# A change to a kernel

A Trainium2 kernel in raw Bass. Each change is traced through the code before it is run; then its result is given, and at the end why.

## The inputs

The reference program's inputs, by name, type and shape:

~~~text
L0_attn_x: float32 [4, 1024, 128]
L0_attn_conv_w: float32 [3, 128]
L0_attn_W_bc: float32 [128, 32]
L0_attn_b_bc: float32 [32]
L0_attn_W_dt: float32 [128, 8]
L0_attn_b_dt: float32 [8]
L0_attn_W_dtp: float32 [8, 128]
L0_attn_b_dtp: float32 [128]
L0_attn_A_log: float32 [128, 16]
L0_attn_Dcoeff: float32 [128]
L0_ffn_w_gate: float32 [352, 128]
L0_ffn_w_up: float32 [352, 128]
L0_ffn_w_down: float32 [128, 352]
~~~

## The kernel

This version passes the check below. Parts that the changes do not touch are left out, as marked.

~~~python
import concourse.bass as bass
from concourse import mybir
from contextlib import ExitStack
fp32 = mybir.dt.float32
bf16 = mybir.dt.bfloat16
u16 = mybir.dt.uint16
ALU = mybir.AluOpType
ACT = mybir.ActivationFunctionType
AX = mybir.AxisListType
BATCH, LENGTH, D = 4, 1024, 128
N = 16
RANK = 8
INNER = 352
UNIT = 512
UNITS = BATCH * LENGTH // UNIT
TILES = UNIT // 128
STATES = 4
E = 128 // STATES
QUADS = D // E
SETS = N // STATES
GROUPS = SETS * QUADS
# ... lines 22 to 24 left out
PAIRS = GROUPS // 2
SET_PAIRS = QUADS // 2
DECAYS = 3
# ... lines 28 to 32 left out
PRODUCTS = 2 * SET_PAIRS
ODD_STATES = 4
X1 = 3
EXPONENT, MAGIC = 0x7F80, 1.5 * 2.0 ** 22
TIE_DOWN = 1.0 - 2.0 ** -23
CODE_SCALE = TIE_DOWN * TIE_DOWN
HIDDEN_SCALE = 2.0
AT = {
    "pe x": 0, "pe conv": (1, 2), "pe z": 4, "pe B": (11, 15, 3, 7), "pe C": (7, 8, 9, 10),
    "pe sum": (7, 11, 15, 2), "pe r": 3, "pe xq": 13, "pe tiles": 14, "pe hq": 3, "pe down": (6, 7),
    "act x": 1, "act tanh": 3, "act abs": 5, "act log": 6, "act C": (8, 9, 10, 11),
    "act r": 3, "act r variance": 4, "act x1": 6, "act xq": 13, "act tiles": 14, "act hq": 4,
    "act variance": 8, "act y": 11,
    "dve u": 4, "dve dt": 8, "dve dtx": 8, "dve tiles": 15,
    "dve x quant": {0: (7, False), 1: (7, False), 2: (8, True), 4: (10, True), 5: (10, False)},
# ... lines 48 to 53 stand in the diff
POOL_NORM, POOL_CODES = 1, 2
PREP_MM, PREP_EVAC = 3 + SETS, 1 + SETS
def blocked(t):
    return t.rearrange("p (b k) -> p b k", k=BLOCK)
def spread_out(t):
    return t.rearrange("p (b a) -> p b a", a=1).broadcast_to([t.shape[0], t.shape[1], BLOCK])
class Unit:
    def __init__(self, first):
        self.first = first
    def at(self, each, more=0):
        return self.first * each + more
# ... lines 65 to 72 left out
def later(s, a, k, ahead, p):
    k += ahead
    unit, k, p = (s, k, p) if k < GROUPS else (a, k - GROUPS, 1 - p)
    return (unit, k, p) if unit is not None else None
class Order:
    def __init__(self, engine, semaphore, per_unit):
        self.engine, self.semaphore, self.per_unit = engine, semaphore, per_unit
    def unit(self, u):
        self.u, self.n = u, 0
    def mark(self, instruction):
        self.n += 1
        return instruction.then_inc(self.semaphore, 1)
    def need(self, n=None):
        self.engine.wait_ge(self.semaphore, self.u.at(self.per_unit, self.n if n is None else n))
def over(t, n):
    return t.rearrange("p (a t) -> p a t", a=1).broadcast_to([t.shape[0], n, t.shape[1]])
def build(nc, x, conv_w, w_bc, b_bc, w_dt, b_dt, w_dtp, b_dtp, a_log, dcoeff, w_gate, w_up, w_down, out):
# ... lines 90 to 93 left out
    with ctx:
        ctx.enter_context(nc.allow_non_contiguous_dma(reason="small weights by column; one row of x per unit"))
        def sb(name, shape, dt=fp32):
# ... lines 97 to 99 left out
        def sem(name):
            return ctx.enter_context(nc.semaphore(name))
        ident = sb("ident", [128, 128])
        gather = sb("gather", [128, E])
# ... lines 104 to 122 left out
        center = sb("center", [128, 128])
        WCOLS = 2 * 3 * D + INNER
        gate_t = sb("gate_t", [128, INNER])
        up_t = sb("up_t", [128, INNER])
# ... lines 127 to 135 left out
        c_rep = [sb(f"c_rep{h}", [128, SETS, UNIT]) for h in range(2)]
        db = [sb(f"db{j}", [128, QUADS, UNIT]) for j in range(DB)]
        states = [sb("states0", [128, GROUPS, UNIT]), sb("states1", [128, ODD_STATES, UNIT])]
        product = sb("product", [128, PRODUCTS, 2, UNIT])
        wdt_t, wdtp = (states[1][0:RANK, 3, i * D:(i + 1) * D] for i in range(2))
        r_feat = sb("r_feat", [128, UNIT])
        norm_bufs = [(sb(f"var{n}", [128, TILES]), sb(f"var_eps{n}", [128, TILES]), sb(f"rstd{n}", [128, TILES]))
                     for n in range(2)]
        x1 = [sb(f"x1_{h}", [128, TILES, D]) for h in range(X1)]
        xq = sb("xq", [128, TILES, D])
        xq_t = sb("xq_t", [128, UNIT])
        gate_tanh = sb("gate_tanh", [128, 2, INNER])
        hidden = sb("hidden", [128, TILES, INNER])
        hq = sb("hq", [128, TILES, INNER])
        hq_t = sb("hq_t", [128, 3, UNIT])
        squares = [t.rearrange("p (q d) -> p q d", q=TILES) for t in (r_feat[:], hq_t[:, 0, :])]
# ... lines 152 to 159 left out
        qx = quant_buffers("qx", TILES * D)
        qh = quant_buffers("qh", TILES * INNER)
        def flat(t):
            return t.rearrange("p q d -> p (q d)")
# ... lines 164 to 172 left out
        tail_q = [Quant([tail_blocks[:, i, n, :] for n in range(3)],
                        [tail_norm[:, i], tail_magic[:, i, 0:INNER // 2].bitcast(bf16)])
                  for i in range(TILES)]
        ps_decay = [pb(f"ps_decay{j}", [128, UNIT]) for j in range(DECAYS)]
        ps_b = pb("ps_b", [128, UNIT])
        ps_y = pb("ps_y", [128, UNIT])
# ... lines 179 to 185 stand in the diff
        alog_in = sem("alog_in")
        w_in = sem("w_in")
        masks = sem("masks")
        taps_ready = sem("taps_ready")
# ... lines 190 to 200 left out
        prep_evac = sem("prep_evac")
# ... lines 202 to 207 left out
        dtx_done = sem("dtx_done")
        dt_in = [sem(f"dt_in{c}") for c in range(QUADS)]
        b_mm = sem("b_mm")
        decay_done = sem("decay_done")
# ... lines 212 to 217 stand in the diff
        gate_mm = sem("gate_mm")
        up_mm = sem("up_mm")
        var_done = [sem(f"var_done{n}") for n in range(2)]
        norm_order = [sem(f"norm_order{n}") for n in range(2)]
        rstd_done = [sem(f"rstd_done{n}") for n in range(2)]
        x1_done = sem("x1_done")
        x_inv_done = sem("x_inv_done")
        x_norm_done = sem("x_norm_done")
        x_magic_done = sem("x_magic_done")
        x_code_order = sem("x_code_order")
        x_code_done = sem("x_code_done")
        xq_done = sem("xq_done")
        xq_evac = sem("xq_evac")
        tanh_g_done = sem("tanh_g_done")
        silu_done = sem("silu_done")
        hidden_done = sem("hidden_done")
        quant_order = sem("quant_order")
        h_inv_done = sem("h_inv_done")
        h_norm_done = sem("h_norm_done")
        h_magic_done = sem("h_magic_done")
        h_code_order = sem("h_code_order")
        h_code_done = sem("h_code_done")
        hq_done = sem("hq_done")
        down_mm = sem("down_mm")
        hq_evac = sem("hq_evac")
        y_done = sem("y_done")
        stored = [sem(f"stored{h}") for h in range(2)]
# ... lines 245 to 250 stand in the diff
        tail_evac = sem("tail_evac")
        tail_down_mm = sem("tail_down_mm")
        block = ctx.enter_context(nc.Block())
        @block.sync
        def _(sp):
            def load(a, o):
                unit = a.at(1)
# ... lines 258 to 261 left out
            def load_halo(a, o):
                row = a.at(UNIT, -1 if o else UNIT)
                if a.beyond(2):
                    sp.wait_ge(sum_done, a.at(SETS, 1 - 2 * SETS))
# ... lines 266 to 274 left out
            ):
                sp.dma_start(dst, src).then_inc(z_in, 16)
# ... lines 277 to 279 left out
            ):
                sp.dma_start(dst, src).then_inc(vec_in, 16)
            channels = a_log.rearrange("(c a e) k -> c a e k", c=QUADS, a=1)
            for c in range(QUADS):
                sp.dma_start(alog[:, c, :], channels[c].broadcast_to([STATES, E, N])).then_inc(alog_in, 16)
# ... lines 285 to 290 left out
            sp.dma_start(wraw[:, 6 * D:6 * D + INNER], w_down).then_inc(w_in, 16)
# ... lines 292 to 298 left out
            def store(h, o):
                unit = h.at(1)
# ... lines 301 to 318 left out
        def _(act):
# ... lines 320 to 322 left out
            def decay(s, k, p):
# ... lines 324 to 328 left out
                nc.scalar.activation(ps_decay[BANK_OF[k]][:], dt_rep[p][:, c, 0, :], ACT.Exp,
                                     scale=aneg[:, c, m:m + 1]).then_inc(decay_done, 1)
# ... lines 331 to 348 left out
            def setup_weights(slot):
                if slot == 2:
                    act.wait_ge(wt_ready, 1)
                    nc.scalar.activation(gate_t[:], ps_f1[:, 0:INNER], ACT.Copy, scale=CODE_SCALE).then_inc(wt_taken, 1)
                    act.wait_ge(wt_ready, 2)
                    nc.scalar.activation(up_t[:], ps_f2[:, 0:INNER], ACT.Copy, scale=CODE_SCALE).then_inc(wt_taken, 1)
                if slot == 4:
                    act.wait_ge(wt_ready, 3)
                    for j, (_, rows) in enumerate(CHUNKS):
                        nc.scalar.activation(down_t[0:rows, j, :], ps_f1[0:rows, j * D:(j + 1) * D], ACT.Copy,
                                             scale=CODE_SCALE / HIDDEN_SCALE).then_inc(wt_taken, 1)
            def prep(a, o, slot):
                if slot == AT["act x"]:
                    act.wait_ge(prep_mm, a.at(PREP_MM, 1))
                    if a.beyond(2):
                        act.wait_ge(sum_done, a.at(SETS, 1 - 2 * SETS))
                    nc.scalar.activation(x_feat[o][:, 1:UNIT + 1], ps_prep[:], ACT.Copy).then_inc(prep_evac, 1)
                if slot == AT["act tanh"]:
# ... lines 367 to 369 left out
                    nc.scalar.activation(tanh_c[:], ps_prep[:], ACT.Tanh).then_inc(tanh_done, 1)
                if slot == AT["act abs"]:
# ... lines 372 to 378 left out
                    nc.scalar.activation(z_log[:], z_log[:], ACT.Exp, scale=-1.0).then_inc(z_evac, 1)
# ... lines 380 to 382 left out
                if slot in AT["act C"]:
                    m = AT["act C"].index(slot)
                    act.wait_ge(prep_mm, a.at(PREP_MM, 4 + m))
                    if m == 0 and a.beyond(2):
                        act.wait_ge(product_done, a.at(PAIRS, -PAIRS))
                    nc.scalar.activation(c_rep[o][:, m, :], ps_prep[:], ACT.Identity,
                                         bias=bbc_rep[:, 1, m:m + 1]).then_inc(prep_evac, 1)
            def variance(u, n, tile):
                if u.beyond(1):
                    act.wait_ge(rstd_done[n], u.at(1))
                for i in range(TILES):
# ... lines 394 to 402 stand in the diff
                if slot == AT["act r"]:
                    act.wait_ge(sum_done, f.at(SETS, SETS))
                    nc.scalar.activation(r_feat[:], ps_y[:], ACT.Copy).then_inc(res_done, 1)
                if slot == AT["act x1"]:
                    act.wait_ge(rstd_done[0], f.at(1, 1))
                    if f.beyond(X1):
                        act.wait_ge(down_mm, f.at(4, 4 - 4 * X1))
                    for i in range(TILES):
                        last = nc.scalar.activation(x1[f.first % X1][:, i, :], r_tile(i), ACT.Copy,
                                                    scale=norm_bufs[0][2][:, i:i + 1])
# ... lines 413 to 425 stand in the diff
                    if slot == AT["act hq"] + j:
                        rows = CHUNKS[j][1]
                        act.wait_ge(down_mm, h.at(4, 1 + j))
                        nc.scalar.activation(hq_t[0:rows, j, :], bank[0:rows, :], ACT.Copy).then_inc(hq_evac, 1)
                if slot == AT["act variance"]:
                    act.wait_ge(down_mm, h.at(4, 4))
                    variance(h, 1, lambda i: bank[:, i * D:(i + 1) * D])
                if slot == AT["act y"]:
                    normalised(h, o, lambda i: bank[:, i * D:(i + 1) * D])
            def normalised(h, o, tile):
                act.wait_ge(rstd_done[1], h.at(1, 1))
# ... lines 437 to 441 left out
                last.then_inc(y_done, 1)
            def step(a, s, f, g, h, p):
                for k in range(GROUPS):
# ... lines 445 to 452 left out
                    if f is not None:
                        gate(f, k)
                    if g is not None:
                        gate(g, k + GROUPS)
                    if h is not None:
                        down(h, 1 - p, k, ps_f2)
# ... lines 459 to 492 stand in the diff
        def _(pool):
            nc.gpsimd.memset(ident[:], 0.0).then_inc(masks, 1)
            pool.wait_ge(masks, 1)
            nc.gpsimd.affine_select(out=ident[:], in_=ident[:], compare_op=ALU.not_equal, fill=1.0, base=0,
# ... lines 497 to 501 left out
            order_x, order_h = Order(pool, x_code_order, POOL_CODES), Order(pool, h_code_order, POOL_CODES)
            def times_c(s, j, p):
                pool.wait_ge(scan_done, s.at(GROUPS, 2 * j + 2))
                if j == 0:
                    pool.wait_ge(prep_evac, s.at(PREP_EVAC, PREP_EVAC))
                if j % SET_PAIRS == 0 and (s.beyond(1) or j >= PRODUCTS):
                    pool.wait_ge(sum_done, s.at(SETS, (j - PRODUCTS) // SET_PAIRS + 1))
# ... lines 509 to 514 stand in the diff
                orders[n].unit(u)
                orders[n].mark(nc.gpsimd.tensor_tensor(var_eps[:], var[:], eps[:], ALU.add))
                orders[n].need()
                nc.gpsimd.tensor_tensor(rstd[:], var_eps[:], power[:], ALU.pow).then_inc(rstd_done[n], 1)
            def code_sum(order, u, b, width, magic_done):
                order.unit(u)
                pool.wait_ge(magic_done, u.at(1, 1))
                order.mark(nc.gpsimd.tensor_tensor(b.norm[:, 0:width], b.norm[:, 0:width], b.magic[:, 0:width], ALU.add))
            def code_sub(order, b, width):
# ... lines 524 to 530 stand in the diff
                    pool.wait_ge(x_inv_done, f.at(1, 1))
# ... lines 532 to 548 stand in the diff
                                            spread_out(qh.inv[:]), ALU.mult).then_inc(h_norm_done, 1)
                if slot == AT["pool h sum"]:
                    code_sum(order_h, g, qh, TILES * INNER, h_magic_done)
                if slot == AT["pool h codes"]:
# ... lines 553 to 559 stand in the diff
                        pool.wait_ge(down_mm, g.at(4, -1))
                    nc.gpsimd.tensor_tensor(blocked(flat(hq[:])), blocked(qh.norm[:]),
                                            spread_out(qh.scale[:]), ALU.mult).then_inc(hq_done, 1)
# ... lines 563 to 570 stand in the diff
                    if f is not None:
                        gate(f, k)
# ... lines 573 to 593 stand in the diff
                    dequantise(i - 1)
                dequantise(TILES - 1)
                norm(g, 1)
                pool.wait_ge(y_done, f.at(1))
                norm(f, 1)
            run(step, tail)
        @block.vector
        def _(dve):
            setup = Order(dve, setup_order, 0)
            order_p = Order(dve, prep_order, DVE_PREP)
            order_g = Order(dve, gate_order, DVE_GATE)
            order_q = Order(dve, quant_order, DVE_QUANT)
# ... lines 606 to 629 left out
            nc.vector.tensor_scalar(skip_diag[:], ident[:], dskip1[:], None, ALU.mult).then_inc(selectors, 1)
            def quant_op(n, src, dst, b, width, twice=1.0):
                blocks = width // BLOCK
                magic, norm = b.magic[:, 0:width], b.norm[:, 0:width]
                if n == 0:
                    return nc.vector.tensor_reduce(out=b.amax[:, 0:blocks], in_=blocked(src), axis=AX.X,
                                                   op=ALU.max, apply_absolute_value=True)
                if n == 1:
                    return nc.vector.tensor_scalar(b.scale[:, 0:blocks], b.amax[:, 0:blocks], 1.0 / (6.0 * TIE_DOWN),
                                                   1e-12 * twice, ALU.mult, ALU.max)
                if n == 2:
                    return nc.vector.reciprocal(b.inv[:, 0:blocks], b.scale[:, 0:blocks])
                if n == 3:
                    return nc.vector.tensor_tensor(blocked(norm), blocked(src), spread_out(b.inv[:, 0:blocks]),
                                                   ALU.mult)
                if n == 4:
                    high = norm.bitcast(u16).rearrange("p (w two) -> p w two", two=2)[:, :, 1]
                    return nc.vector.tensor_scalar(magic.bitcast(u16), high, EXPONENT, None, ALU.bitwise_and)
                if n == 5:
                    return nc.vector.tensor_scalar(magic, magic, 1.0, MAGIC, ALU.max, ALU.mult)
                if n == 6:
                    return nc.vector.tensor_tensor(norm, norm, magic, ALU.add)
                if n == 7:
                    return nc.vector.tensor_tensor(norm, norm, magic, ALU.subtract)
                return nc.vector.tensor_tensor(blocked(dst), blocked(norm), spread_out(b.scale[:, 0:blocks]),
                                               ALU.mult)
# ... lines 656 to 665 left out
            def times_b(s, m, p):
                dve.wait_ge(b_mm, s.at(SETS, m + 1))
# ... lines 668 to 670 left out
                if s.beyond(1) or m >= DB:
                    dve.wait_ge(scan_done, s.at(GROUPS, QUADS * (m - DB + 1)))
                nc.vector.scalar_tensor_tensor(
                    out=db[m % DB][:], in0=over(ps_b[:], QUADS), scalar=bbc_rep[:, 0, m:m + 1], in1=dt_rep[p][:, :, 1, :],
                    op0=ALU.add, op1=ALU.mult).then_inc(db_done, 1)
            def scan(s, k, p):
                ring = states[p].shape[1]
                if p == 1 and k >= ring:
                    dve.wait_ge(product_done, s.at(PAIRS, (k - ring) // 2 + 1))
                elif s.beyond(2):
                    dve.wait_ge(product_done, s.at(PAIRS, (k - ring - GROUPS) // 2 + 1))
                dve.wait_ge(decay_done, s.at(GROUPS, k + 1))
                dve.wait_ge(db_done, s.at(SETS, k // QUADS + 1))
                nc.vector.tensor_tensor_scan(
# ... lines 685 to 687 left out
                    op0=ALU.mult, op1=ALU.add).then_inc(scan_done, 1)
            def prep(a, o, slot):
                if slot == AT["dve dtx"]:
                    order_p.need()
                    assert order_p.n == DVE_PREP
                    nc.vector.tensor_tensor(dtx[:, 1, :], dtx[:, 0, :], x_feat[o][:, 1:UNIT + 1],
                                            ALU.mult).then_inc(dtx_done, 1)
            def u_of(a, o):
                dve.wait_ge(tanh_done, a.at(1, 1))
                if a.beyond(2):
                    dve.wait_ge(b_mm, a.at(SETS, -SETS))
                nc.vector.scalar_tensor_tensor(
                    out=u_feat[o][:], in0=tanh_c[:], scalar=1.0, in1=ps_prep[:],
                    op0=ALU.add, op1=ALU.mult).then_inc(u_done, 1)
            def dt(a, o):
                dve.wait_ge(log_done, a.at(1, 1))
                if a.beyond(1):
                    for c in range(QUADS):
# ... lines 706 to 712 stand in the diff
                        order_g.unit(f)
                        dve.wait_ge(x1_done, f.at(1, 1))
                        if f.beyond(1):
                            dve.wait_ge(xq_done, f.at(1))
                    elif n == 4:
                        dve.wait_ge(x_norm_done, f.at(1, 1))
                    else:
                        order_g.need()
                    last = quant_op(n, src, None, qx, TILES * D)
                    if n == 2:
                        last.then_inc(x_inv_done, 1)
# ... lines 724 to 734 stand in the diff
                    i = slot - AT["dve tiles"]
                    if i == 0 and f.beyond(1):
# ... lines 737 to 749 stand in the diff
                        dve.wait_ge(hidden_done, g.at(TILES, TILES))
                        if g.beyond(1):
                            dve.wait_ge(hq_done, g.at(1))
                    elif n == 4:
                        dve.wait_ge(h_norm_done, g.at(1, 1))
                    else:
                        order_q.need()
                    last = quant_op(n, flat(hidden[:]), None, qh, TILES * INNER, HIDDEN_SCALE)
                    if n == 2:
                        last.then_inc(h_inv_done, 1)
# ... lines 760 to 770 stand in the diff
                for k in range(GROUPS):
                    at = later(s, a, k, LEAD, p) if (k + LEAD) % QUADS == 0 else None
                    if at:
                        times_b(at[0], at[1] // QUADS, at[2])
                    if k == AT["dve u"] and a is not None:
# ... lines 776 to 778 left out
                    if k == AT["dve dt"] and a is not None:
                        dt(a, 1 - p)
                    for early in (True, False):
                        if not early and s is not None:
                            scan(s, k, p)
# ... lines 784 to 789 stand in the diff
                        prep(a, 1 - p, k)
            def tail(f, g, h, p):
                def in_step(place):
                    slot, early = place
                    return 2 * slot + (not early)
# ... lines 795 to 808 stand in the diff
                    elif n == 0:
                        dve.wait_ge(hidden_done, f.at(TILES, i + 1))
                    else:
                        order_t.need(needed)
# ... lines 813 to 826 stand in the diff
                        a = op(0, i, None)
                    if i:
                        b = op(5, i - 1, b)
# ... lines 830 to 840 stand in the diff
            pe.wait_ge(masks, 2)
            def setup(slot):
                if slot == 1:
                    pe.wait_ge(taps_ready, 1)
                if slot == 3:
                    pe.wait_ge(z_in, 16 * 4)
                    nc.tensor.matmul(ps_f1[:, 0:D], wdt_t, wdtp, start=True, stop=True)
                    nc.tensor.matmul(ps_f1[:, D:D + 1], wdtp, bdt[:], start=True, stop=True).then_inc(z_weights, 1)
# ... lines 849 to 866 left out
            def sum_states(s, m, p):
                if m == 0 and s.beyond(1):
                    pe.wait_ge(res_done, s.at(1))
                pe.wait_ge(product_done, s.at(PAIRS, (m + 1) * SET_PAIRS))
                if m == 0:
                    for c in range(QUADS):
                        nc.tensor.matmul(ps_y[c * E:(c + 1) * E, :], skip_diag[:, c * E:(c + 1) * E],
                                         x_feat[p][:, 1:UNIT + 1], start=True, stop=False)
                for c in range(QUADS):
                    last = nc.tensor.matmul(ps_y[c * E:(c + 1) * E, :], gather[:],
                                            product[:, (m * SET_PAIRS + c // 2) % PRODUCTS, c % 2, :],
                                            start=False, stop=(m == SETS - 1))
                last.then_inc(sum_done, 1)
# ... lines 880 to 914 left out
            def gate(f, slot):
# ... lines 916 to 947 left out
            def project(bank, columns, x1_tile, hq_chunk):
                nc.tensor.matmul(bank[:, columns], ident[:], x1_tile, start=True, stop=False)
                for j, (_, rows) in enumerate(CHUNKS):
                    last = nc.tensor.matmul(bank[:, columns], hq_chunk(j, rows), down_t[0:rows, j, :],
                                            start=False, stop=(j == 2))
                return last
            def down(h, slot, bank, bank_free=None):
                for j, (start, rows) in enumerate(CHUNKS):
                    if slot == AT["pe hq"] + j:
                        if j == 0:
                            pe.wait_ge(hq_done, h.at(1, 1))
                            if bank_free is not None:
                                pe.wait_ge(*bank_free)
                        else:
                            pe.wait_ge(hq_evac, h.at(3, j))
                        for i in range(TILES):
                            last = nc.tensor.transpose(bank[0:rows, i * 128:(i + 1) * 128],
                                                       hq[:, i, start:start + rows], ident[:])
                        last.then_inc(down_mm, 1)
                if slot in AT["pe down"]:
                    n = AT["pe down"].index(slot)
                    each = TILES // len(AT["pe down"])
                    if n == 0:
                        pe.wait_ge(hq_evac, h.at(3, 3))
                    for i in range(n * each, (n + 1) * each):
                        last = project(bank, slice(i * D, (i + 1) * D), x1[h.first % X1][:, i, :],
                                       lambda j, rows: hq_t[0:rows, j, i * 128:(i + 1) * 128])
                    if i == TILES - 1:
                        last.then_inc(down_mm, 1)
            def step(a, s, f, g, h, p):
                for k in range(GROUPS):
# ... lines 979 to 992 left out
                    if g is not None:
                        gate(g, k + GROUPS)
                    if f is not None:
                        gate(f, k)
                    if h is not None:
                        down(h, k, ps_f2, (hidden_done, g.at(TILES, TILES)))
# ... lines 999 to 1024 stand in the diff
                    last.then_inc(tail_turned, 1)
# ... lines 1026 to 1036 stand in the diff
                    down(g, slot, ps_b)
                for i in range(1, TILES):
                    turn(i)
                    project_tile(i - 1)
# ... lines 1041 to 1059 left out
~~~

## The check

Each version is built for the chip and then run in the instruction-level simulator with its race detector on. The run must end, and the outputs must be finite and agree with the reference within bounds. A version can fail by a data race, a semaphore race, a deadlock, NaN or inf, wrong values, a read of memory that it has not written, or a refusal by the build. The simulator fills memory that was never written with NaN and refuses most reads of bytes that still belong to an earlier tile.

## Change 1, to the kernel above

~~~diff
--- before.py
+++ after.py
@@ -48,6 +48,7 @@
     "dve h quant": {0: (3, False), 1: (3, False), 2: (4, False), 4: (9, True), 5: (9, False)},
     "pool r norm": 4, "pool x norm": 8, "pool xq": 10, "pool h norm": 6, "pool norm": 8,
     "pool h sum": 12, "pool h codes": 14, "pool hq": GROUPS,
+    "dve h codes at the end": {10: 6, 12: 7},
 }
 DVE_PREP, DVE_GATE, DVE_QUANT = 1, 3, 3
 ACT_PREP = 1
@@ -179,7 +180,7 @@
         ps_prep = pb("ps_prep", [128, UNIT])
         ps_f1 = pb("ps_f1", [128, 512])
         ps_f2 = pb("ps_f2", [128, 512])
-        tail_banks = (ps_decay[2], ps_y, ps_f1, ps_f2)
+        tail_gate = ((ps_f1, ps_f2), (ps_decay[2], ps_y))
         taps_in = sem("taps_in")
         z_in = sem("z_in")
         vec_in = sem("vec_in")
@@ -212,6 +213,7 @@
         db_done = sem("db_done")
         scan_done = sem("scan_done")
         product_done = sem("product_done")
+        last_product = sem("last_product")
         sum_done = sem("sum_done")
         res_done = sem("res_done")
         gate_order = sem("gate_order")
@@ -245,6 +247,8 @@
         tail_order = sem("tail_order")
         tail_inv_done = sem("tail_inv_done")
         tail_norm_done = sem("tail_norm_done")
+        tail_magic_done = sem("tail_magic_done")
+        tail_sum_done = sem("tail_sum_done")
         tail_code_done = sem("tail_code_done")
         tail_hq_done = sem("tail_hq_done")
         tail_turned = sem("tail_turned")
@@ -394,9 +398,9 @@
                     last = nc.scalar.activation(squares[n][:, i], tile(i), ACT.Square, scale=D ** -0.5,
                                                 accum_out=norm_bufs[n][0][:, i:i + 1])
                 last.then_inc(var_done[n], 1)
-            def r_tile(i):
-                return ps_f1[:, i * D:(i + 1) * D]
-            def gate(f, slot):
+            def gate(f, slot, bank=ps_f1):
+                def r_tile(i):
+                    return bank[:, i * D:(i + 1) * D]
                 if slot == AT["act r variance"]:
                     act.wait_ge(gate_mm, f.at(2 + TILES, 1))
                     variance(f, 0, r_tile)
@@ -413,13 +417,13 @@
                     last.then_inc(x1_done, 1)
                 if slot == AT["act xq"]:
                     act.wait_ge(gate_mm, f.at(2 + TILES, 2))
-                    nc.scalar.activation(xq_t[:], ps_f1[:], ACT.Copy).then_inc(xq_evac, 1)
+                    nc.scalar.activation(xq_t[:], bank[:], ACT.Copy).then_inc(xq_evac, 1)
                 if 0 <= slot - AT["act tiles"] < TILES:
                     i = slot - AT["act tiles"]
                     act.wait_ge(gate_mm, f.at(2 + TILES, 3 + i))
                     if f.beyond(1) or i >= 2:
                         act.wait_ge(silu_done, f.at(TILES, i - 1))
-                    nc.scalar.activation(gate_tanh[:, i % 2, :], ps_f1[:, 0:INNER], ACT.Tanh,
+                    nc.scalar.activation(gate_tanh[:, i % 2, :], bank[:, 0:INNER], ACT.Tanh,
                                          scale=0.5).then_inc(tanh_g_done, 1)
             def down(h, o, slot, bank):
                 for j in range(len(CHUNKS)):
@@ -459,34 +463,40 @@
                     if a is not None:
                         prep(a, 1 - p, k)
             def tail(f, g, h, p):
-                for slot in range(GROUPS, AT["act tiles"] + TILES):
-                    gate(g, slot)
+                gate(g, AT["act tiles"] + 2, ps_b)
                 gate(f, AT["act r"])
+                gate(g, AT["act tiles"] + 3)
+                gate(f, AT["act r variance"], ps_decay[0])
                 for j in range(2):
                     down(h, p, AT["act hq"] + j, ps_prep)
-                gate(f, AT["act r variance"])
+                gate(f, AT["act x1"], ps_decay[0])
                 down(h, p, AT["act hq"] + 2, ps_prep)
-                gate(f, AT["act x1"])
                 down(h, p, AT["act variance"], ps_prep)
-                gate(f, AT["act xq"])
+                gate(f, AT["act xq"], ps_decay[1])
                 down(h, p, AT["act y"], ps_prep)
-                for slot in range(AT["act tiles"], AT["act tiles"] + TILES):
-                    gate(f, slot)
-                for j in range(3):
-                    down(g, 1 - p, AT["act hq"] + j, ps_b)
                 for i in range(TILES):
+                    gate(f, AT["act tiles"] + i, tail_gate[i % 2][0])
+                def turned(i):
                     act.wait_ge(tail_turned, i + 1)
                     bank, rows = ps_decay[i % 2], CHUNKS[2][1]
                     nc.scalar.activation(tail_hq_t[:, i, 0:256], bank[:, 0:256], ACT.Copy).then_inc(tail_evac, 1)
                     nc.scalar.activation(tail_hq_t[0:rows, i, 256:384], bank[0:rows, 256:384],
                                          ACT.Copy).then_inc(tail_evac, 1)
-                    if i == 1:
-                        down(g, 1 - p, AT["act variance"], ps_b)
+                for j in range(3):
+                    down(g, 1 - p, AT["act hq"] + j, ps_b)
+                turned(0)
+                down(g, 1 - p, AT["act variance"], ps_b)
+                for i in range(1, TILES):
+                    turned(i)
                 down(g, 1 - p, AT["act y"], ps_b)
                 def tail_tile(i):
-                    return tail_banks[i][:, 0:D]
-                act.wait_ge(tail_down_mm, TILES)
-                variance(f, 1, tail_tile)
+                    return ps_prep[:, i * D:(i + 1) * D]
+                act.wait_ge(rstd_done[1], f.at(1))
+                for i in range(TILES):
+                    act.wait_ge(tail_down_mm, i + 1)
+                    last = nc.scalar.activation(squares[1][:, i], tail_tile(i), ACT.Square, scale=D ** -0.5,
+                                                accum_out=norm_bufs[1][0][:, i:i + 1])
+                last.then_inc(var_done[1], 1)
                 normalised(f, p, tail_tile)
             run(step, tail)
         @block.gpsimd
@@ -509,6 +519,15 @@
                 first = 2 * j % states[p].shape[1]
                 nc.gpsimd.tensor_tensor(product[:, j % PRODUCTS], states[p][:, first:first + 2, :],
                                         over(c_rep[p][:, j // SET_PAIRS, :], 2), ALU.mult).then_inc(product_done, 1)
+            def last_times_c(s, p):
+                j = PAIRS - 1
+                pool.wait_ge(sum_done, s.at(SETS, (j - PRODUCTS) // SET_PAIRS + 1))
+                for i in range(2):
+                    k = 2 * j + i
+                    pool.wait_ge(scan_done, s.at(GROUPS, k + 1))
+                    one = nc.gpsimd.tensor_tensor(product[:, j % PRODUCTS, i], states[p][:, k % states[p].shape[1], :],
+                                                  c_rep[p][:, j // SET_PAIRS, :], ALU.mult)
+                    one.then_inc(product_done if i else last_product, 1)
             def norm(u, n):
                 var, var_eps, rstd = norm_bufs[n]
                 pool.wait_ge(var_done[n], u.at(1, 1))
@@ -524,7 +543,7 @@
                 order.need()
                 order.mark(nc.gpsimd.tensor_tensor(b.norm[:, 0:width], b.norm[:, 0:width], b.magic[:, 0:width],
                                                    ALU.subtract))
-            def gate(f, slot, coded=False):
+            def gate(f, slot):
                 if slot == AT["pool r norm"]:
                     norm(f, 0)
                 if slot == AT["pool x norm"]:
@@ -532,17 +551,14 @@
                     nc.gpsimd.tensor_tensor(blocked(qx.norm[:]), blocked(flat(x1[f.first % X1][:])),
                                             spread_out(qx.inv[:]), ALU.mult).then_inc(x_norm_done, 1)
                 if slot == AT["pool xq"]:
-                    if coded:
-                        pool.wait_ge(x_code_done, 1)
-                    else:
-                        code_sum(order_x, f, qx, TILES * D, x_magic_done)
-                        code_sub(order_x, qx, TILES * D)
-                        order_x.need()
+                    code_sum(order_x, f, qx, TILES * D, x_magic_done)
+                    code_sub(order_x, qx, TILES * D)
+                    order_x.need()
                     if f.beyond(1):
                         pool.wait_ge(gate_mm, f.at(2 + TILES, 2 - 2 - TILES))
                     nc.gpsimd.tensor_tensor(blocked(flat(xq[:])), blocked(qx.norm[:]),
                                             spread_out(qx.scale[:]), ALU.mult).then_inc(xq_done, 1)
-            def quant(g, slot, coded=False):
+            def quant(g, slot, coded=0):
                 if slot == AT["pool h norm"]:
                     pool.wait_ge(h_inv_done, g.at(1, 1))
                     nc.gpsimd.tensor_tensor(blocked(qh.norm[:]), blocked(flat(hidden[:])),
@@ -553,7 +569,7 @@
                     code_sub(order_h, qh, TILES * INNER)
                 if slot == AT["pool hq"]:
                     if coded:
-                        pool.wait_ge(h_code_done, 1)
+                        pool.wait_ge(h_code_done, coded)
                     else:
                         order_h.need()
                     if g.beyond(1):
@@ -563,8 +579,11 @@
             def step(a, s, f, g, h, p):
                 for k in range(GROUPS):
                     if s is not None and k % 2:
-                        times_c(s, k // 2, p)
-                    if g is not None:
+                        if k == GROUPS - 1 and s.first == UNITS - 1:
+                            last_times_c(s, p)
+                        else:
+                            times_c(s, k // 2, p)
+                    if g is not None and not (a is None and k >= AT["pool h sum"]):
                         quant(g, k)
                     if h is not None:
                         quant(h, k + GROUPS)
@@ -573,21 +592,23 @@
                     if h is not None and k == AT["pool norm"]:
                         norm(h, 1)
             def tail(f, g, h, p):
-                quant(h, AT["pool hq"])
+                quant(h, AT["pool hq"], 1)
                 norm(f, 0)
+                pool.wait_ge(x_magic_done, UNITS)
                 quant(g, AT["pool h norm"])
-                gate(f, AT["pool x norm"])
-                gate(f, AT["pool xq"], True)
                 norm(h, 1)
                 def normalise(i):
                     pool.wait_ge(tail_inv_done, i + 1)
                     nc.gpsimd.tensor_tensor(blocked(tail_norm[:, i]), blocked(hidden[:, i, :]),
                                             spread_out(tail_q[i].inv), ALU.mult).then_inc(tail_norm_done, 1)
                 def dequantise(i):
+                    pool.wait_ge(tail_sum_done, i + 1)
+                    nc.gpsimd.tensor_tensor(tail_q[i].norm, tail_q[i].norm, tail_q[i].magic,
+                                            ALU.subtract).then_inc(tail_code_done, 1)
                     pool.wait_ge(tail_code_done, i + 1)
                     nc.gpsimd.tensor_tensor(blocked(tail_hq[:, i]), blocked(tail_norm[:, i]),
                                             spread_out(tail_q[i].scale), ALU.mult).then_inc(tail_hq_done, 1)
-                quant(g, AT["pool hq"], True)
+                quant(g, AT["pool hq"], 2)
                 normalise(0)
                 for i in range(1, TILES):
                     normalise(i)
@@ -706,7 +727,7 @@
                         dve.wait_ge(dt_in[c], a.at(16 * STATES))
                 order_p.unit(a)
                 order_p.mark(nc.vector.tensor_tensor(dtx[:, 0, :], z_relu[:], z_log[:], ALU.add))
-            def gate(f, slot, early, coded=False):
+            def gate(f, slot, early, banks=(ps_f1, ps_f2)):
                 src = flat(x1[f.first % X1][:])
                 for n in [n for n, place in AT["dve x quant"].items() if place == (slot, early)]:
                     if n == 0:
@@ -724,11 +745,6 @@
                     elif n == 5:
                         last.then_inc(x_magic_done, 1)
                         assert order_g.n == DVE_GATE, order_g.n
-                        if coded:
-                            dve.wait_ge(x_magic_done, f.at(1, 1))
-                            order_g.mark(quant_op(6, src, None, qx, TILES * D))
-                            order_g.need()
-                            quant_op(7, src, None, qx, TILES * D).then_inc(x_code_done, 1)
                     else:
                         order_g.mark(last)
                 if 0 <= slot - AT["dve tiles"] < TILES and not early:
@@ -737,13 +753,20 @@
                         dve.wait_ge(h_norm_done, f.at(1))
                     dve.wait_ge(tanh_g_done, f.at(TILES, i + 1))
                     nc.vector.scalar_tensor_tensor(
-                        out=hidden[:, i, :], in0=gate_tanh[:, i % 2, :], scalar=1.0, in1=ps_f1[:, 0:INNER],
+                        out=hidden[:, i, :], in0=gate_tanh[:, i % 2, :], scalar=1.0, in1=banks[0][:, 0:INNER],
                         op0=ALU.add, op1=ALU.mult).then_inc(silu_done, 1)
                     dve.wait_ge(silu_done, f.at(TILES, i + 1))
                     dve.wait_ge(up_mm, f.at(TILES, i + 1))
-                    nc.vector.tensor_tensor(hidden[:, i, :], hidden[:, i, :], ps_f2[:, 0:INNER],
+                    nc.vector.tensor_tensor(hidden[:, i, :], hidden[:, i, :], banks[1][:, 0:INNER],
                                             ALU.mult).then_inc(hidden_done, 1)
-            def quant(g, slot, early, coded=False):
+            def code_h(g, n):
+                if n == 6:
+                    dve.wait_ge(h_magic_done, g.at(1, 1))
+                    order_q.mark(quant_op(6, None, None, qh, TILES * INNER))
+                else:
+                    order_q.need()
+                    quant_op(7, None, None, qh, TILES * INNER).then_inc(h_code_done, 1)
+            def quant(g, slot, early):
                 for n in [n for n, place in AT["dve h quant"].items() if place == (slot, early)]:
                     if n == 0:
                         order_q.unit(g)
@@ -760,11 +783,6 @@
                     elif n == 5:
                         last.then_inc(h_magic_done, 1)
                         assert order_q.n == DVE_QUANT, order_q.n
-                        if coded:
-                            dve.wait_ge(h_magic_done, g.at(1, 1))
-                            order_q.mark(quant_op(6, None, None, qh, TILES * INNER))
-                            order_q.need()
-                            quant_op(7, None, None, qh, TILES * INNER).then_inc(h_code_done, 1)
                     else:
                         order_q.mark(last)
             def step(a, s, f, g, h, p):
@@ -784,6 +802,8 @@
                         if g is not None:
                             gate(g, k + GROUPS, early)
                             quant(g, k, early)
+                            if a is None and not early and k in AT["dve h codes at the end"]:
+                                code_h(g, AT["dve h codes at the end"][k])
                         if f is not None:
                             gate(f, k, early)
                     if a is not None:
@@ -795,14 +815,32 @@
                 order_t = Order(dve, tail_order, 0)
                 order_t.unit(f)
                 h_places = AT["dve h quant"]
-                for slot in range(GROUPS, AT["dve tiles"] + TILES):
-                    gate(g, slot, False)
+                for i in range(1, TILES):
+                    gate(g, AT["dve tiles"] + i, False, (ps_b, ps_prep) if i == 2 else (ps_f1, ps_f2))
                 for place in sorted({h_places[n] for n in (0, 1, 2)}, key=in_step):
                     quant(g, *place)
-                for place in sorted(set(AT["dve x quant"].values()), key=in_step):
-                    gate(f, *place, True)
+                src = flat(x1[f.first % X1][:])
+                dve.wait_ge(x1_done, f.at(1, 1))
+                dve.wait_ge(xq_done, f.at(1))
+                order_g.unit(f)
+                for n in range(9):
+                    if n == 6:
+                        dve.wait_ge(x_magic_done, f.at(1, 1))
+                    elif n:
+                        order_g.need()
+                    if n == 8:
+                        dve.wait_ge(gate_mm, g.at(2 + TILES, 2))
+                    last = quant_op(n, src, flat(xq[:]), qx, TILES * D)
+                    if n == 5:
+                        last.then_inc(x_magic_done, 1)
+                    elif n == 8:
+                        last.then_inc(xq_done, 1)
+                    else:
+                        order_g.mark(last)
                 for place in sorted({h_places[n] for n in (4, 5)}, key=in_step):
-                    quant(g, *place, True)
+                    quant(g, *place)
+                for n in (6, 7):
+                    code_h(g, n)
                 def op(n, i, needed):
                     if n == 4:
                         dve.wait_ge(tail_norm_done, i + 1)
@@ -813,14 +851,14 @@
                     last = quant_op(n, hidden[:, i, :], None, tail_q[i], INNER, HIDDEN_SCALE)
                     if n == 2:
                         last.then_inc(tail_inv_done, 1)
-                    elif n == 7:
-                        last.then_inc(tail_code_done, 1)
+                    elif n == 6:
+                        last.then_inc(tail_sum_done, 1)
                     else:
                         order_t.mark(last)
                     return order_t.n
                 for i in range(TILES + 1):
                     if i < TILES:
-                        gate(f, AT["dve tiles"] + i, False)
+                        gate(f, AT["dve tiles"] + i, False, tail_gate[i % 2])
                     if i:
                         b = op(4, i - 1, None)
                     if i < TILES:
@@ -830,11 +868,9 @@
                     if i < TILES:
                         a = op(1, i, a)
                     if i:
-                        b = op(6, i - 1, b)
+                        op(6, i - 1, b)
                     if i < TILES:
                         op(2, i, a)
-                    if i:
-                        op(7, i - 1, b)
             run(step, tail)
         @block.tensor
         def _(pe):
@@ -999,26 +1035,61 @@
                     if a is not None:
                         prep(a, 1 - p, k)
             def tail(f, g, h, p):
-                gate(g, GROUPS)
-                sum_states(f, SETS - 1, p)
-                gate(g, GROUPS + 1)
-                down(h, AT["pe hq"], ps_prep, (prep_evac, UNITS * PREP_EVAC))
-                gate(f, AT["pe r"])
+                def last_sum():
+                    m = SETS - 1
+                    for c in range(QUADS):
+                        if c == 0:
+                            pe.wait_ge(product_done, f.at(PAIRS, PAIRS - 1))
+                        if c == 2:
+                            pe.wait_ge(last_product, 1)
+                        if c == 3:
+                            pe.wait_ge(product_done, f.at(PAIRS, PAIRS))
+                        last = nc.tensor.matmul(ps_y[c * E:(c + 1) * E, :], gather[:],
+                                                product[:, (m * SET_PAIRS + c // 2) % PRODUCTS, c % 2, :],
+                                                start=False, stop=True)
+                    last.then_inc(sum_done, 1)
+                pe.wait_ge(db_done, UNITS * SETS)
+                pe.wait_ge(prep_evac, UNITS * PREP_EVAC)
+                nc.tensor.matmul(ps_b[:, 0:INNER], xq_t[:, 256:384], gate_t[:], start=True, stop=True)\
+                  .then_inc(gate_mm, 1)
+                nc.tensor.matmul(ps_prep[:, 0:INNER], xq_t[:, 256:384], up_t[:], start=True, stop=True)\
+                  .then_inc(up_mm, 1)
+                last_sum()
+                pe.wait_ge(silu_done, g.at(TILES, 2))
+                nc.tensor.matmul(ps_f1[:, 0:INNER], xq_t[:, 384:512], gate_t[:], start=True, stop=True)\
+                  .then_inc(gate_mm, 1)
+                pe.wait_ge(res_done, f.at(1, 1))
+                for i in range(TILES):
+                    last = nc.tensor.matmul(ps_decay[0][:, i * D:(i + 1) * D], r_feat[:, i * 128:(i + 1) * 128],
+                                            center[:], start=True, stop=True)
+                last.then_inc(gate_mm, 1)
+                pe.wait_ge(hidden_done, g.at(TILES, 2))
+                nc.tensor.matmul(ps_f2[:, 0:INNER], xq_t[:, 384:512], up_t[:], start=True, stop=True)\
+                  .then_inc(up_mm, 1)
+                down(h, AT["pe hq"], ps_prep, (hidden_done, g.at(TILES, 3)))
                 for j in range(1, 3):
                     down(h, AT["pe hq"] + j, ps_prep)
                 for slot in AT["pe down"]:
                     down(h, slot, ps_prep)
-                for slot in (AT["pe xq"], *range(AT["pe tiles"], AT["pe tiles"] + TILES)):
-                    gate(f, slot)
-                down(g, AT["pe hq"], ps_b, (db_done, UNITS * SETS))
+                pe.wait_ge(xq_done, f.at(1, 1))
+                for i in range(TILES):
+                    last = nc.tensor.transpose(ps_decay[1][:, i * 128:(i + 1) * 128], xq[:, i, :], ident[:])
+                last.then_inc(gate_mm, 1)
+                pe.wait_ge(xq_evac, f.at(1, 1))
+                for i in range(TILES):
+                    for bank, w, free, done in zip(tail_gate[i % 2], (gate_t, up_t), (silu_done, hidden_done),
+                                                   (gate_mm, up_mm)):
+                        if i != 1:
+                            pe.wait_ge(free, f.at(TILES, max(i - 1, 0)))
+                        nc.tensor.matmul(bank[:, 0:INNER], xq_t[:, i * 128:(i + 1) * 128], w[:],
+                                         start=True, stop=True).then_inc(done, 1)
+                down(g, AT["pe hq"], ps_b)
                 for j in range(1, 3):
                     down(g, AT["pe hq"] + j, ps_b)
                 def turn(i):
                     pe.wait_ge(tail_hq_done, i + 1)
                     if i >= 2:
                         pe.wait_ge(tail_evac, 2 * (i - 1))
-                    else:
-                        pe.wait_ge(scan_done, UNITS * GROUPS)
                     for j, (start, rows) in enumerate(CHUNKS):
                         last = nc.tensor.transpose(ps_decay[i % 2][0:rows, j * 128:(j + 1) * 128],
                                                    tail_hq[:, i, start:start + rows], ident[:])
@@ -1026,11 +1097,8 @@
                 def project_tile(i):
                     pe.wait_ge(tail_evac, 2 * (i + 1))
                     if i == 0:
-                        pe.wait_ge(scan_done, UNITS * GROUPS)
-                        pe.wait_ge(res_done, UNITS)
-                    if i == 2:
-                        pe.wait_ge(hidden_done, UNITS * TILES)
-                    project(tail_banks[i], slice(0, D), x1[f.first % X1][:, i, :],
+                        pe.wait_ge(y_done, f.at(1, -1))
+                    project(ps_prep, slice(i * D, (i + 1) * D), x1[f.first % X1][:, i, :],
                             lambda j, rows: tail_hq_t[0:rows, i, j * 128:(j + 1) * 128]).then_inc(tail_down_mm, 1)
                 turn(0)
                 for slot in AT["pe down"]:
~~~

### Trace

1. The diff, in order.
 - `AT`: a new entry runs code ops 6 and 7 on the Vector engine at slots 10 and 12 of the ending step.
 - Banks and semaphores: `tail_banks` becomes `tail_gate`; `last_product`, `tail_magic_done` and `tail_sum_done` are new.
 - ScalarE: `gate` takes a bank, and the tail uses ps_b, ps_decay[0], ps_decay[1], tail_gate and ps_prep.
 - Pool: `last_times_c` splits the last product. `quant` takes a count for `h_code_done`, code ops are skipped when `a is None`, x quantisation is dropped from the tail, and the subtract moves into `dequantise`.
 - VectorE: `gate` takes banks, `code_h` is split out and called twice, and the tail runs all nine x ops.
 - TensorE: `last_sum`, explicit tile matmuls, and tail projection into ps_prep.

2. Constants: UNITS = 8, SETS = 4, QUADS = 4, GROUPS = 16, PAIRS = 8, SET_PAIRS = 2, PRODUCTS = 4, TILES = 4. The ending step has a = None and s = 7, so f = 6, g = 5, h = 4. The tail gets f = 7, g = 6, h = 5, which agrees with `h_code_done` being awaited at 1 for h and at 2 for g.

3. Could the split product lose a half? `last_times_c` has j = 7, k = 14 and 15, and slot 7 % 4 = 3. With a ring of 4 the state slots are 2 and 3, and with 16 they are 14 and 15, the same as the old `first`. It waits for `sum_done` s.at(4, 2), which freed slots 2 and 3 from set 1. Half 0 raises `last_product`, and half 1 raises `product_done` to 64. `last_sum` with m = 3 reads slot 2 for c = 0, 1 after 63, product[3, 0] for c = 2 after `last_product`, and product[3, 1] for c = 3 after 64. Every read has its writer behind a wait.

4. Are the borrowed banks free? ps_b takes tile 2 of unit 6 after `db_done` 32, so all `times_b` reads are over. ps_prep takes it after `prep_evac` 40, the last C evacuation. ps_f1 waits for `silu_done` 26, which is tile 1's read, and ps_f2 for `hidden_done` 26. ps_decay[0] is written after TensorE has passed `product_done` 64, and Pool raised that only after `scan_done` 128, so no scan still reads the bank. `down(h, …, ps_prep)` waits for `hidden_done` 27, which is tile 2's second read. These close.

5. Gate counts for unit 6: tiles 0 and 1 bring `gate_mm` to 36+4 in the step. Tile 2 gives 41, tile 3 gives 42, and r of unit 7 gives 43. ScalarE waits for 41 for tile 2, 42 for tile 3 and 43 for the variance. Its order (tile 2, r copy, tile 3, variance) follows TensorE's (tile 2, last_sum, tile 3, r); TensorE's `res_done` 8 comes from a copy ahead of the tile 3 tanh. No cycle appears here.

6. Now `order_q`, whose `Order(dve, quant_order, DVE_QUANT)` has per_unit = 3. `need` waits for `self.u.at(self.per_unit, self.n)`, which is 3·unit + n. That is right only if every earlier unit added exactly 3. In `quant`, ops 0, 1 and 4 are marked, while op 2 goes to `h_inv_done` and op 5 to `h_magic_done`. That is three, and the assert `order_q.n == DVE_QUANT` checks it at op 5. Does `code_h` add more?

7. It does: `order_q.mark(quant_op(6, None, None, qh, TILES * INNER))`. Before the change this fourth mark was reached only with `coded=True`, for unit 6 in the tail, the last unit to use `order_q`; unit 7 uses `order_t`. Now `if a is None and not early and k in AT["dve h codes at the end"]` calls it for g = 5 at slot 10, and unit 6 still uses `order_q` afterwards.

8. Values of `quant_order`: units 0 to 4 leave 15. Unit 5's ops 0, 1 and 4 give 16, 17 and 18. Op 5 then passes the assert with n = 3. `code_h(5, 6)` marks n = 4, giving 19, and `code_h(5, 7)` needs 15 + 4 = 19, its own mark, which is correct. Unit 5 therefore leaves 19 where unit 6's base assumes 18.

9. Unit 6 in the tail runs `for place in sorted({h_places[n] for n in (0, 1, 2)}, …): quant(g, *place)`. Place (3, False) gives ops 0 and 1, place (4, False) op 2. Op 0 sets u = 6, n = 0, writes `b.amax`, and on completing raises 19 to 20. Op 1 calls `need()`, which waits for 18 + 1 = 19. Op 7 of unit 5 already waited for that value, so it holds before op 0 is issued. Op 1 reads `b.amax` with nothing behind op 0.

10. Does another wait separate them? For n = 1 the branch is only `else: order_q.need()`, and the two ops are adjacent on one queue. The Trainium skill's VectorE: DVE Perf Modes page states that the per-op drain does not make a same-engine read-after-write safe, and that a statistic from a reduce used by the next op was read stale without a semaphore. Queue order is therefore no cover.

11. The slip goes on. Op 2 needs 20, which op 0 supplies, while op 1's `b.scale` write is announced by 21. Op 4 brings 22. `code_h(6, 7)` needs 18 + 4 = 22, which op 4 met, while op 6's sum is announced by 23, so op 7 reads `norm` under the running add.

12. Does `order_g` share this? Unit 7 is its last user, and units 0 to 6 leave 21 with three marks each. In the tail, ops 0 to 4 need 22 upward in sequence, op 5 goes to `x_magic_done`, which op 6 awaits, and op 7 needs op 6's own mark. That one is exact. `order_t` has per_unit 0 and takes explicit counts; op 6 now raises `tail_sum_done`, which Pool awaits before its subtract. Its `tail_code_done` wait follows the subtract, so it is sound. `tail_magic_done` is unused in the printed lines.

13. Weighing: the banks, split product and tile counts close. The `quant_order` offset of one is fixed by the program, so on every schedule unit 6's scale op reads `qh.amax` with no completed wait on the reduce. Wrong numbers could follow, but the unordered write and read are what the race detector should meet first. All increments come from one engine in order, so a data race is the better description than a semaphore race.

Verdict before the run: it fails with a data race (chance of passing: 4 in 100).

### Result

The version failed with a data race.

~~~text
RaceCondition: Single-core race (core 0)
READ(qh_amax) without proper synchronization with prior op WRITE(qh_amax) which is DVE instruction #334, but this READ is only synchronized with DVE instructions through #333.
Prior Instruction I-2527 : DVE TensorReduce wait:S[hq_done]>=6 out=[dt.float32@qh_amax_set:[[88, 128], [1, 88]]] in=[dt.float32@hidden_set:[[1408, 128], [16, 88], [1, 16]]] op=AluOpType.max axis=AxisListType.X apply_absolute_value=True  update:S[quant_order]++1
Current Instruction I-2529 : DVE TensorScalarPtr wait:S[quant_order]>=19 out=[dt.float32@qh_scale_set:[[88, 128], [1, 88]]] in=[dt.float32@qh_amax_set:[[88, 128], [1, 88]], 0.16666668653488395, 0.000000000002] op0=AluOpType.mult reverse0=False op1=AluOpType.max reverse1=False apply_transpose=False is_tensor_scalar_addr=False is_scalar_tensor_tensor=False is_tensor_tensor_scan=False negate_second_output=False  update:S[quant_order]++1
~~~

## Trying a fix

Steps 6 to 9 found it: `code_h`'s mark leaves `quant_order` at 19, so unit 6's scale op, I-2529, waits for 19 before I-2527 raises it to 20. Sum marks need a separate semaphore; the unused `tail_magic_done` gives its place to `h_sum_done`.

~~~diff
--- before.py
+++ after.py
@@ -248,5 +248,5 @@
         tail_inv_done = sem("tail_inv_done")
         tail_norm_done = sem("tail_norm_done")
-        tail_magic_done = sem("tail_magic_done")
+        h_sum_done = sem("h_sum_done")
         tail_sum_done = sem("tail_sum_done")
         tail_code_done = sem("tail_code_done")
@@ -763,7 +763,7 @@
                 if n == 6:
                     dve.wait_ge(h_magic_done, g.at(1, 1))
-                    order_q.mark(quant_op(6, None, None, qh, TILES * INNER))
+                    quant_op(6, None, None, qh, TILES * INNER).then_inc(h_sum_done, 1)
                 else:
-                    order_q.need()
+                    dve.wait_ge(h_sum_done, g.at(1, 4 - UNITS))
                     quant_op(7, None, None, qh, TILES * INNER).then_inc(h_code_done, 1)
             def quant(g, slot, early):
~~~

Unit 5 now leaves `quant_order` at 18, so unit 6's needs of 19, 20 and 21 each name their own producer. `h_sum_done` reaches 1 for unit 5 and 2 for unit 6, matching 5 + 4 - 8 and 6 + 4 - 8, and the number of semaphores is unchanged. The risk left is a second fault behind the first, above all in aliases of the tail buffers that left-out lines define; the printed waits of the tail appear to close. Chance of passing: 80 in 100.

The patched version failed with a data race.

~~~text
PsumBankConflict: PSUM bank conflict (core 0): Activation READ(ps_prep) and the earlier PE WRITE(ps_prep) both use PSUM bank 5, partitions 0-31, and nothing orders them: the earlier instruction is PE instruction #651 and engine Activation is only synchronized with PE instructions through #643. Two engines may not access one 2048-byte PSUM bank within the same 32-partition quadrant at the same time, reads included and whether or not their bytes overlap (here partitions 0-127 on PE and 0-127 on Activation): the bank is one single-ported RAM per partition and the hardware does not arbitrate. On trn2 the NEFF runs to completion and NRT reports TRAINIUM_NC_ERROR_TYPE_PSUM_COLLISION (NRT_EXEC_COMPLETED_WITH_ERR, code 1004), a colliding read can return corrupted data and a colliding Activation or DVE write is mostly dropped; measured for every pairing of a PE write, an Activation read or write and a DVE read or write in one block, clean across quadrants and across banks. Order the two with a semaphore wait, or put them on different banks. (neuron-cc's scheduler fences such pairs, in a pass 
~~~

### A second try, on top of the first

The first fault is gone; the run reaches a second that it hid. Activation reads ps_prep, ordered only behind PE #643, while PE #651 writes it; the end of the message is cut. In the tail `project_tile` puts all four tiles into ps_prep, and the change's per-tile loop starts a Square at `act.wait_ge(tail_down_mm, i + 1)`. #643 and #651 are likely the last matmuls of tiles 0 and 1. Disjoint columns do not help, as the bank is single-ported. A wait for `TILES` would cure it but undo the per-tile variance, so each tile needs its own bank: ps_prep, ps_f1, ps_f2 and ps_y. The first is free after `y_done`, the next two after hidden tile 2 of unit 7, and ps_y after its tile 3.

~~~diff
--- before.py
+++ after.py
@@ -182,4 +182,5 @@
         ps_f2 = pb("ps_f2", [128, 512])
         tail_gate = ((ps_f1, ps_f2), (ps_decay[2], ps_y))
+        tail_banks = (ps_prep, ps_f1, ps_f2, ps_y)
         taps_in = sem("taps_in")
         z_in = sem("z_in")
@@ -491,5 +492,5 @@
                 down(g, 1 - p, AT["act y"], ps_b)
                 def tail_tile(i):
-                    return ps_prep[:, i * D:(i + 1) * D]
+                    return tail_banks[i][:, 0:D]
                 act.wait_ge(rstd_done[1], f.at(1))
                 for i in range(TILES):
@@ -1099,5 +1100,9 @@
                     if i == 0:
                         pe.wait_ge(y_done, f.at(1, -1))
-                    project(ps_prep, slice(i * D, (i + 1) * D), x1[f.first % X1][:, i, :],
+                    if i == 1:
+                        pe.wait_ge(hidden_done, f.at(TILES, 3))
+                    if i == 3:
+                        pe.wait_ge(hidden_done, f.at(TILES, TILES))
+                    project(tail_banks[i], slice(0, D), x1[f.first % X1][:, i, :],
                             lambda j, rows: tail_hq_t[0:rows, i, j * 128:(j + 1) * 128]).then_inc(tail_down_mm, 1)
                 turn(0)
~~~

Each Square now reads a bank that no later projection writes. `hidden_done` 31 and 32 cover the last VectorE reads of ps_f1, ps_f2 and ps_y, and the tanh reads precede those. Neither wait depends on a projection, so no cycle appears, and no PSUM is added. The risk left is a third fault, in the final variance or normalisation, or in left-out buffer aliases that the run has not yet reached. Chance of passing: 85 in 100.

The patched version passed the check.

The run confirms both patches together; the first did not pass alone, the second was not run alone, and the patched version was not run on a chip. They cure both faults. The `hidden_done` waits add no order, since `tail_hq_done` already follows those reads; the packing of the tail projections into `ps_prep` is given up. The first forecast's "the printed waits of the tail appear to close" is false: `act.wait_ge(tail_down_mm, i + 1)` left the projections of tiles 2 and 3 into that bank unordered with Squares of earlier tiles. The second try's reading of #643 and #651 does not fit the printed order. Before its first Square ScalarE passes `turned(3)`, which waits for `tail_turned` 4, and TensorE does `turn(3)` after the projections of tiles 0 and 1. Each projection is four matmuls, so #643 is likely the last transpose of `turn(3)`, and #651, eight later, the last matmul of tile 3; the call for tile 3 stands in left-out lines. So "each tile needs its own bank" was too strict: tiles 0 and 1 are both projected before the first Square and could share one.

## Why change 1 failed

The first rule is in the code: `need` waits for `self.u.at(self.per_unit, self.n)`, so every earlier unit must have added exactly `DVE_QUANT` marks. The assert runs at op 5, before the extra mark. In the earlier passing kernel that mark fell only on the last unit using `order_q`, so no later base shifted.

The second rule is that two engines may not be in one PSUM bank and 32-partition quadrant at once, whatever the columns. Before the change two things protected these lines: `tail_banks` gave each tile its own bank, and ScalarE waited for `tail_down_mm` to reach `TILES`. The change removed both.

A chip could be harmed by both (not run). The VectorE: DVE Perf Modes page says the drain does not make a same-engine read-after-write safe, though its measured cases differ in form from this one. The PSUM page records wrong data from colliding reads.

The trace in hindsight. The forecast was right. Steps 7 to 10 decided it. Step 12 has one false count: "ops 0 to 4 need 22 upward". Op 0 has no `need`; ops 1 to 5 need 22 to 26, op 7 needs 27 and op 8 needs 28, so its conclusion that `order_g` is exact stands. The unit numbers in step 2 rest on the left-out `run`; `hq_done>=6` supports unit 6 in the tail. The later slips in step 11 follow from the same offset, but the first run stopped before them; the patched version lacks that offset.

Step 13's "the banks" close is too wide, as the first try's run showed. Step 4 did not look at the four tail projections into `ps_prep`, where nothing orders ScalarE's squares of tiles 0 and 1 with the projections of tiles 2 and 3, nor its square of tile 2 with the projection of tile 3. The pass of the patched version agrees with the split-product and tile-count closures of steps 3 to 5, which it left as they were.

To carry over. When a marked operation starts to run for a unit that is no longer the last user of a shared counter, recount the increments per unit against the constant from which later units compute their base. An assert placed before the extra mark cannot catch the surplus. When tiles are gathered into one PSUM bank, check that no other engine reads an early tile while a later one is being written in the same 32-partition quadrant.
